# Decoder layer: attention, convolution mixing of context, quantised gated feed-forward

A Trainium2 kernel in raw Bass, and a series of changes to it. Each change is traced through the code, then its result is given.

The attention part runs one round per batch element, two rounds to a trip of the hardware loops, with separate instruction streams for the queues and engines that are ordered by counting semaphores alone. `load` brings a batch into `x_in`, the Vector engine takes its statistics in `row_stats`, GpSimd turns them into `rstd` in `norm`, and `normalise` writes `x_n`, which the Tensor engine transposes in the "X" jobs. Jobs share G = 3 PSUM banks: `g_full` counts finished jobs, the Scalar engine's `high` and the Vector engine's `low` drain all but the "O" jobs into fp16 high and low parts (`low` alone drains an "O" job, into `x_out`), and `g_free` hands the banks back. Meanwhile the scores, exponentials and value products of the current batch run, and GpSimd forms pairwise products of context for the second part. `mixer` then overlaps convolution, two layer norms, int8 rounding and a gated feed-forward over NH = 32 blocks.

## The inputs

The reference program's inputs, by name, type and shape:

~~~text
x: float32 [16, 256, 512]
ctx_2048: float32 [16, 256, 512]
L0_attn_q_w: float32 [512, 512]
L0_attn_q_b: float32 [512]
L0_attn_k_w: float32 [512, 512]
L0_attn_k_b: float32 [512]
L0_attn_v_w: float32 [512, 512]
L0_attn_v_b: float32 [512]
L0_attn_o_w: float32 [512, 512]
L0_attn_o_b: float32 [512]
L0_xattn_ssm_kernel: float32 [32, 512]
L0_xattn_D: float32 [32]
L0_ffn_w_gate_up: float32 [2816, 512]
L0_ffn_w_down: float32 [512, 1408]
~~~

## The kernel

This version passes the check below. Parts that the changes do not touch are left out, as marked.

~~~python
from contextlib import ExitStack
import concourse.bass as bass
from concourse import mybir
F32 = mybir.dt.float32
F32R = mybir.dt.float32r
F16 = mybir.dt.float16
BF16 = mybir.dt.bfloat16
ALU = mybir.AluOpType
ACT = mybir.ActivationFunctionType
AX_X = mybir.AxisListType.X
P = 128
B, S, D = 16, 256, 512
TT, DT = S // P, D // P
H, HD = 16, 32
HPT = P // HD
SCALE = 1.0 / HD ** 0.5
EPS_LN = 1e-5
PCOL = 3 * P
VW = HD + 1
VP = HD + 2
NH, HJ = 32, 8
LT = D // P
HB = 8
PAIRS = HJ * (HJ + 1) // 2
WRAP = HJ + HJ // 2
PM = LT
NQ = 2 * NH
TAPS = D + P
I_FF = 1408
CH = [(0, 512), (512, 512), (1024, 384)]
IT = I_FF // P
QMAX, EPS_Q = 127.0, 1e-8
FAR = 3.0e38
UP = 64.0
MAGIC = 1.5 * 2.0 ** 23
def reached(eng, sem, value):
    if not isinstance(value, int) or value > 0:
        eng.wait_ge(sem, value)
def shifted(tile, n, d0, nd):
# ... lines 40 to 43 left out
    return bass.AP(ap.tensor, ap.offset + d0 * HB, dims)
def alone(eng, sem):
    eng.wait_ge(sem, 1)
ROUND = [("QK", 0, 1, 0, 1), ("QK", 1, 1, 2, 3), ("QK", 2, 1, 4, 5), ("QK", 3, 1, 6, 7), ("A", 0, -1, 8, 8), ("V", 0, 1, 8, 9),
         ("A", 1, -1, 10, 10), ("V", 1, 1, 10, 11), ("X", 0, 2, 12, 12), ("X", 1, 2, 13, 13),
         ("O", 0, -1, 13, 14), ("O", 1, -1, 14, 15)]
G = 3
# ... lines 51 to 53 left out
JOBS_END = [("A", 0, -1, 0, 0), ("A", 1, -1, 0, 0), ("O", 0, -1, 0, 0), ("O", 1, -1, 0, 0)]
LOOP0, LOOP1 = 2, B - 2
PAIRS_HIGH = (8, 12, 15, 3)
def round_jobs(i):
    return [j for j in ROUND if not isinstance(i, int) or 0 <= i + j[2] < B and (i, j[0]) != (0, "V")]
# ... lines 59 to 62 left out
def jobs_before(i):
    return count_before(i, len)
def hi_before(i):
    return count_before(i, lambda jobs: sum(j[0] != "O" for j in jobs))
def first_bank(i):
    return jobs_before(i if isinstance(i, int) else LOOP0) % G
def x_before(i):
    n_o = 2 if not isinstance(i, int) or i > 1 else 0
    return jobs_before(i) - n_o
def decoder(nc, x, ctxr, kerpad, dvec, wqT, wkT, wvT, woT, bq, bk, bv, bo, w1, w2, eye, anti, mask, out):
    x1d = nc.dram_tensor("x_after_attention", (B, S, D), F32, kind="Internal").ap()
    kvd = nc.dram_tensor("kv_pairs", (NQ, P, 2 * PM * PAIRS * HB), F16, kind="Internal").ap()
    tapd = nc.dram_tensor("taps", (NH, 2, TAPS), F16, kind="Internal").ap()
    with ExitStack() as top:
        eye_f = top.enter_context(nc.sbuf_tensor("eye_f", [P, P], F32))
        eye_b = top.enter_context(nc.sbuf_tensor("eye_b", [P, P], BF16))
        w_raw = [top.enter_context(nc.sbuf_tensor(f"w_raw{p}", [P, DT, D], F32)) for p in range(2)]
# ... lines 80 to 84 left out
def attention(nc, ctx, x, wqT, wkT, wvT, woT, bq, bk, bv, bo, w1, eye, mask, x1d, eye_f, eye_b, w_raw,
              ctxr, kerpad, dvec, kvd, tapd):
    sb = lambda n, s, d: ctx.enter_context(nc.sbuf_tensor(n, s, d))
    ps = lambda n, s, d: ctx.enter_context(nc.psum_tensor(n, s, d))
    sem = lambda n: ctx.enter_context(nc.semaphore(n))
    w_hi = [sb(f"w{n}_hi", [P, DT, D], F16) for n in "qkvo"]
    w_lo = [sb(f"w{n}_lo", [P, DT, D], F16) for n in "qkvo"]
    mask_f = sb("mask_f", [P, S], F32)
    masked = [sb(f"masked{p}", [P, PCOL], F32) for p in range(2)]
    bq_s, bk_s = sb("bq_s", [P, DT], F32), sb("bk_s", [P, DT], F32)
    bv_b, bo_b = sb("bv_b", [P, D], F32), sb("bo_b", [P, D], F32)
    half_neg = sb("half_neg", [P, TT], F32)
    eps = sb("eps", [P, TT], F32)
    raw = [w_raw[n % 2][:] for n in range(4)]
    bq_raw = sb("bq_raw", [P, DT], F32)
    x_in = sb("x_in", [P, TT, D + 1], F32)
    x_n = sb("x_n", [P, TT, D + 1], F32)
    x_res = sb("x_res", [P, TT, D], F32)
    x_out = sb("x_out", [P, TT, D], F32)
    stats = sb("stats", [P, TT, 6], F32)
    mv = sb("mv", [P, TT, 2], F32)
    var_e = sb("var_e", [P, TT], F32)
    rstd = sb("rstd", [P, TT], F32)
    xT_hi = [sb(f"xT_hi{p}", [P, DT, S], F16) for p in range(2)]
    xT_lo = [sb(f"xT_lo{p}", [P, DT, S], F16) for p in range(2)]
    q_hi, q_lo = sb("q_hi", [P, DT, S], F16), sb("q_lo", [P, DT, S], F16)
# ... lines 111 to 139 left out
    small_done = sem("small_done")
    ones_set = sem("ones_set")
    started = sem("started")
    x_loaded = sem("x_loaded")
    res_loaded = sem("res_loaded")
    res_biased = sem("res_biased")
    stats_done = sem("stats_done")
    var_done = sem("var_done")
    rstd_done = sem("rstd_done")
    raw_stats = sem("raw_stats")
    xn_done = sem("xn_done")
    g_full = sem("g_full")
    g_hi = sem("g_hi")
    g_free = sem("g_free")
    stacked = sem("stacked")
    s_full = sem("s_full")
    max_done = sem("max_done")
    exp_done = sem("exp_done")
    t_full = sem("t_full")
# ... lines 159 to 174 left out
    SMALLS = [(bq_raw[:], bq), (bk_s[:], bk), (mask_f[:, S - P:], mask), (bv_b[:], bv.broadcast_to([P, D])), (bo_b[:], bo.broadcast_to([P, D]))]
    SMALL = len(SMALLS)
# ... lines 177 to 179 left out
            for r, (q, k) in enumerate(((q_hi, k_hi), (q_hi, k_lo), (q_lo, k_hi))):
                yield q_st[p][HD * r:HD * r + HD, j], q[rows]
                yield k_st[p][HD * r:HD * r + HD, j], k[rows]
    with nc.Block() as block:
        @block.sync
        def _(sp):
            def load(i):
                alone(sp, started)
                reached(sp, xn_done, i * TT)
                sp.dma_start(x_in[:, :, 0:D], x[bass.ds(i, 1)].rearrange("a (t p) d -> p (a t) d", p=P)).then_inc(x_loaded, 16)
            def load_weights(n, w):
                reached(sp, w_split, n - 1)
                sp.dma_start(raw[n], w.rearrange("(t p) o -> p t o", p=P)).then_inc(w_in[n], 16)
            def stack(i, p, before):
                alone(sp, started)
                sp.wait_ge(g_free, before)
                for dst, src in stack_parts(p):
                    sp.dma_start(dst, src).then_inc(stacked, 16)
            def residual(i):
                sp.dma_start(x_res[:], x[bass.ds(i, 1)].rearrange("a (t p) d -> p (a t) d", p=P)).then_inc(res_loaded, 16)
            def store(i, done):
                alone(sp, started)
                sp.wait_ge(g_free, done)
                sp.dma_start(x1d[bass.ds(i, 1)].rearrange("a (t p) d -> p (a t) d", p=P), x_out[:]).then_inc(x_stored, 16)
            def load_ctx(i, k):
                alone(sp, started)
# ... lines 206 to 226 left out
            def body(i, p):
                jobs = round_jobs(i)
                first, last = isinstance(i, int) and i == 0, isinstance(i, int) and i == B - 1
                if has(jobs, "X"):
                    load(i + 2)
                if not first:
                    load_ctx(i, 1)
                    store_pairs(i - 1, 2)
                load_ctx(i, 2)
                if not first:
                    store_pairs(i - 1, 3)
                if has(jobs, "QK"):
                    k = 1 + max(n for n, j in enumerate(jobs) if j[0] == "QK")
                    stack(i + 1, 1 - p, jobs_before(i) + k)
                load_ctx(i, 3)
                store_pairs(i, 0)
                if not last:
                    load_ctx(i + 1, 0)
                store_pairs(i, 1)
                if has(jobs, "O"):
                    store(i - 1, jobs_before(i) + len(jobs))
                residual(i)
# ... lines 249 to 269 left out
        def _(pool):
            nc.gpsimd.memset(tap_f[:, TAPS - 1:TAPS], 0.0)
            for p in range(2):
                nc.gpsimd.memset(v_hi[p][:, :, :, HD:VP], UP).then_inc(ones_set, 1)
                nc.gpsimd.memset(v_lo[p][:, :, :, HD:VP], 0.0).then_inc(ones_set, 1)
            def norm(i):
                pool.wait_ge(stats_done, i + 1)
                nc.gpsimd.tensor_tensor(var_e[:], mv[:, :, 1], eps[:], ALU.add).then_inc(var_done, 1)
                pool.wait_ge(var_done, i + 1)
                nc.gpsimd.tensor_tensor(rstd[:], var_e[:], half_neg[:], ALU.pow).then_inc(rstd_done, 1)
            def value_bias(i, p, g):
                pool.wait_ge(att_done, i * HPT + g + 1)
                a = att[p][:, :, g * P:(g + 1) * P]
                nc.gpsimd.tensor_tensor(a, a, bv_b[:, None, g * P:(g + 1) * P].broadcast_to([P, TT, P]),
                                        ALU.add).then_inc(attb_done, 1)
            def pairs(i, k):
                q, c, f, w = i * 4 + k, c_in[k % 2], kv_f[k % 2], HJ * HB
                pool.wait_ge(ctx_in[k % 2], 16 * (i * 2 + k // 2 + 1))
                reached(pool, kv_low, q - 1)
                nc.gpsimd.tensor_tensor(f[:, :, 0:4 * w].rearrange("p m (d c) -> p m d c", d=4),
                                        c[:, :, None, 0:w].broadcast_to([P, PM, 4, w]), shifted(c, PM, 0, 4), ALU.mult)
                nc.gpsimd.tensor_tensor(f[:, :, 4 * w:], c[:, :, 0:w // 2], c[:, :, w // 2:w], ALU.mult).then_inc(kv_made, 1)
            def pairs_low(i, k):
                pool.wait_ge(kv_high, i * 4 + k + 1)
                nc.gpsimd.tensor_tensor(kv_s[k % 2][:, 1], kv_f[k % 2][:], kv_s[k % 2][:, 0], ALU.subtract).then_inc(kv_low, 1)
            norm(0)
            norm(1)
            pool.wait_ge(taps_in, 48)
            nc.gpsimd.tensor_tensor(tap_f[:, P - 1:P], tap_f[:, P - 1:P], tap_d[:], ALU.add).then_inc(taps_made, 1)
            pool.wait_ge(taps_high, 1)
            nc.gpsimd.tensor_tensor(tap_s[:, 1], tap_f[:], tap_s[:, 0], ALU.subtract).then_inc(taps_low, 1)
            pool.wait_ge(small_in, 16 * SMALL)
            def body(i, p):
                jobs = round_jobs(i)
                first = isinstance(i, int) and i == 0
                if has(jobs, "O"):
                    value_bias(i - 1, 1 - p, HPT - 1)
                    pool.wait_ge(res_loaded, i * 16)
                    nc.gpsimd.tensor_tensor(x_res[:], x_res[:], bo_b[:, None, :].broadcast_to([P, TT, D]),
                                            ALU.add).then_inc(res_biased, 1)
                pairs(i, 0)
                if not first:
                    pairs_low(i - 1, 3)
                value_bias(i, p, 0)
                if has(jobs, "X"):
                    norm(i + 2)
                pairs(i, 1)
                pairs_low(i, 0)
                value_bias(i, p, 1)
                pairs(i, 2)
                pairs_low(i, 1)
                value_bias(i, p, 2)
                pairs(i, 3)
                pairs_low(i, 2)
# ... lines 324 to 336 left out
        def _(pe):
# ... lines 338 to 340 left out
            def split3(dst, lhs, rhs, t0=0, t1=DT):
# ... lines 342 to 346 left out
                return mm
            def job(i, p, n, k, jobs, step, bank, x_done):
                name, m, off, s0, s1 = jobs[k]
                if step == s0:
                    reached(pe, g_free, n - G + 1)
                if name == "X":
                    pe.wait_ge(xn_done, (i + off) * TT + m + 1)
                    for t in range(DT):
                        mm = nc.tensor.transpose(bank[:, t * P:(t + 1) * P], x_n[:, m, t * P:(t + 1) * P], eye_f[:])
                    mm.then_inc(g_full, 1)
                if name == "A":
                    pe.wait_ge(attb_done, (i + off + 1) * HPT)
                    for t in range(DT):
                        mm = nc.tensor.transpose(bank[:, t * P:(t + 1) * P], att[1 - p][:, m, t * P:(t + 1) * P], eye_f[:])
                    mm.then_inc(g_full, 1)
                if name == "QK":
                    q = (p + off) % 2
# ... lines 364 to 370 left out
                    if step == s1:
                        mm.then_inc(g_full, 1)
                if name == "V":
                    q = (p + off) % 2
                    mm = split3(bank[:], lambda t: (xT_hi[q][:, t, m * P:(m + 1) * P], xT_lo[q][:, t, m * P:(m + 1) * P]),
                                lambda t: (w_hi[2][:, t, :], w_lo[2][:, t, :]), *share(step, s0, s1))
                    if step == s1:
                        mm.then_inc(g_full, 1)
                if name == "O":
                    if step == s0:
# ... lines 381 to 384 left out
                    if step == s1:
                        mm.then_inc(g_full, 1)
            def scores(hn, h, p):
                reached(pe, max_done, hn - 1)
# ... lines 389 to 422 left out
            def body(i, p):
                jobs, n0, bank0 = round_jobs(i), jobs_before(i), first_bank(i)
                first = isinstance(i, int) and i == 0
                pe.wait_ge(stacked, (i + 1) * (24 * 16))
                for s in range(H):
                    hn = i * H + s
                    scores(hn, s, p)
                    if s >= 2 or not first:
                        turn(hn - 2, (s - 2) % H)
                    for k, j in enumerate(jobs):
                        if j[3] <= s <= j[4]:
                            job(i, p, n0 + k, k, jobs, s, g_ps[(bank0 + k) % G], x_before(i))
                    if s == 3:
                        pe.wait_ge(g_free, n0 - 2)
                        if first:
                            pe.wait_ge(ones_set, 4)
                    if s >= 3 or not first:
                        values(hn - 3, (s - 3) % H, i * HPT + (s - 3) // HPT, p if s >= 3 else 1 - p)
# ... lines 441 to 456 left out
        def _(act):
            def high(i, p, n, job, bank):
                name, m, off, _, _ = job
                if name == "O":
                    return
                q = (p + off) % 2
                act.wait_ge(g_full, n + 1)
                if name == "X":
                    ins = nc.scalar.copy(xT_hi[q][:, :, m * P:(m + 1) * P], bank[:].rearrange("p (t c) -> p t c", t=DT))
                if name == "A":
                    ins = nc.scalar.copy(aT_hi[:, m], bank[:].rearrange("p (t c) -> p t c", t=DT))
                if name == "QK":
                    if m == 0:
                        reached(act, stacked, (i + off) * (24 * 16))
                    nc.scalar.activation(q_hi[:, m, :], bank[:, 0:S], ACT.Identity, bias=bq_s[:, m:m + 1])
                    ins = nc.scalar.activation(k_hi[:, m, :], bank[:, S:2 * S], ACT.Identity, bias=bk_s[:, m:m + 1])
                if name == "V":
                    ins = nc.scalar.copy(v_hi[q][:, m, :, 0:HD], bank[:].rearrange("p (h c) -> p h c", h=H))
                ins.then_inc(g_hi, 1)
            def exps(hn, h):
                act.wait_ge(max_done, hn + 1)
                reached(act, t_full, hn - 1)
                for t, (at, w) in enumerate(((0, P), (P, S))):
                    ins = nc.scalar.activation(prob[h % 2][:, at:at + w], masked[h % 2][:, at:at + w], ACT.Exp,
                                               bias=negmax[:, h % 2, t:t + 1], scale=-1.0)
                ins.then_inc(exp_done, 1)
            def prob_high(hn, h):
                act.wait_ge(t_full, hn + 1)
                reached(act, pv_done, hn - 1)
                nc.scalar.copy(pT_hi[h % 2][:], t_ps[h % 2][:, 0:PCOL]).then_inc(phi_done, 1)
            def pairs_high(i, k):
                act.wait_ge(kv_made, i * 4 + k + 1)
                reached(act, kv_stored[k % 2], 16 * (i * 2 + k // 2))
                nc.scalar.copy(kv_s[k % 2][:, 0], kv_f[k % 2][:]).then_inc(kv_high, 1)
            def weights_high(n):
                act.wait_ge(*((wq_scaled, 1) if n == 0 else (w_in[n], 16)))
                if n < 2:
                    nc.scalar.copy(w_hi[n][:], raw[n]).then_inc(w_hi_done, 1)
                else:
                    nc.scalar.activation(w_hi[n][:], raw[n], ACT.Copy, scale=UP).then_inc(w_hi_done, 1)
            act.dma_start(eye_f[:], eye).then_inc(eye_in, 16)
            for dst, src in SMALLS:
                act.dma_start(dst, src).then_inc(small_in, 16)
            weights_high(0)
            weights_high(1)
            act.wait_ge(eye_in, 16)
            act.wait_ge(small_in, 16 * SMALL)
            nc.scalar.copy(eye_b[:], eye_f[:])
            nc.scalar.mul(bq_s[:], bq_raw[:], SCALE).then_inc(small_done, 1)
            for k, j in enumerate(JOBS0):
                if k == TT:
                    weights_high(2)
                high(0, 0, k, j, g_ps[k % G])
            weights_high(3)
            act.wait_ge(taps_made, 1)
            nc.scalar.copy(tap_s[:, 0], tap_f[:]).then_inc(taps_high, 1)
            def body(i, p):
                jobs, n0, bank0 = round_jobs(i), jobs_before(i), first_bank(i)
                for s in range(H + 1):
                    hn = i * H + s
                    for k, j in enumerate(jobs):
                        if j[4] == s - 1:
                            high(i, p, n0 + k, j, g_ps[(bank0 + k) % G])
                    if s < H:
                        if s >= 2 or not (isinstance(i, int) and i == 0):
                            prob_high(hn - 2, (s - 2) % H)
                        exps(hn, s)
                    if s == PAIRS_HIGH[3] and not (isinstance(i, int) and i == 0):
                        pairs_high(i - 1, 3)
                    for k in range(3):
                        if s == PAIRS_HIGH[k]:
                            pairs_high(i, k)
            for i in range(LOOP0):
                body(i, i % 2)
            with act.Fori(LOOP0, LOOP1 - 1, 2) as i:
                body(i, 0)
                body(i + 1, 1)
# ... lines 534 to 542 left out
        def _(dve):
            def low(i, p, n, job, bank, h):
                name, m, off, _, _ = job
                q = (p + off) % 2
                if name == "O":
                    dve.wait_ge(g_full, n + 1)
                    dve.wait_ge(res_biased, i + off + 1)
                    reached(dve, x_stored, (i + off) * 16)
                    nc.vector.scalar_tensor_tensor(out=x_out[:, m, :], in0=bank[:], scalar=1.0 / UP, in1=x_res[:, m, :],
                                                   op0=ALU.mult, op1=ALU.add).then_inc(g_free, 1)
                    return
                dve.wait_ge(g_hi, h + 1)
# ... lines 555 to 563 left out
                    ins = nc.vector.scalar_tensor_tensor(out=k_lo[:, m, :], in0=bank[:, S:2 * S], scalar=bk_s[:, m:m + 1],
                                                         in1=k_hi[:, m, :], op0=ALU.add, op1=ALU.subtract)
                if name == "V":
                    ins = nc.vector.tensor_tensor(v_lo[q][:, m, :, 0:HD], bank[:].rearrange("p (h c) -> p h c", h=H),
                                                  v_hi[q][:, m, :, 0:HD], ALU.subtract)
                ins.then_inc(g_free, 1)
            def row_stats(i):
                dve.wait_ge(x_loaded, 16 * (i + 1))
                for t in range(TT):
                    ins = nc.vector.bn_stats(stats[:, t, :], x_in[:, t, 0:D])
                ins.then_inc(raw_stats, 1)
                alone(dve, raw_stats)
                dve.wait_ge(raw_stats, i + 1)
                for t in range(TT):
                    ins = nc.vector.bn_aggr(mv[:, t, :], stats[:, t, :])
                ins.then_inc(stats_done, 1)
            def normalise(i, after):
                dve.wait_ge(rstd_done, i + 1)
                reached(dve, g_full, after)
                for t in range(TT):
                    nc.vector.tensor_scalar(x_n[:, t, :], x_in[:, t, :], mv[:, t, 0:1], rstd[:, t:t + 1],
                                            ALU.subtract, ALU.mult).then_inc(xn_done, 1)
            def maxima(hn, h):
                for count in (hn + 1, hn - 1):
                    if not isinstance(count, int):
                        dve.lower_val(count)
                alone(dve, small_done)
                dve.wait_ge(s_full, hn + 1)
                reached(dve, exp_done, hn - 1)
                for t, (at, w) in enumerate(((0, P), (P, S))):
                    ins = nc.vector.tensor_tensor_reduce(masked[h % 2][:, at:at + w], s_ps[h % 2][:, at:at + w], mask_f[:, S - w:S],
                                                         -1.0, FAR, ALU.add, ALU.min, negmax[:, h % 2, t:t + 1])
                ins.then_inc(max_done, 1)
            def prob_low(hn, h):
                dve.wait_ge(phi_done, hn + 1)
                nc.vector.tensor_tensor(pT_lo[h % 2][:], t_ps[h % 2][:, 0:PCOL], pT_hi[h % 2][:],
                                        ALU.subtract).then_inc(plo_done, 1)
            def divide(gn, g, p):
                dve.wait_ge(pv_done, (gn + 1) * HPT)
# ... lines 603 to 606 left out
                for t in range(TT):
                    ins = nc.vector.tensor_tensor(
                        att[p][:, t, g * P:(g + 1) * P].rearrange("p (h c) -> p h c", h=HPT), o[:, t, :, 0:HD],
                        rsum[:, g % 2, t, :].unsqueeze(2).broadcast_to([P, HPT, HD]), ALU.mult)
                ins.then_inc(att_done, 1)
            def weights_low(n):
                dve.wait_ge(w_hi_done, n + 1)
                if n < 2:
                    nc.vector.tensor_tensor(w_lo[n][:], raw[n], w_hi[n][:], ALU.subtract).then_inc(w_split, 1)
                else:
                    nc.vector.scalar_tensor_tensor(out=w_lo[n][:], in0=raw[n], scalar=UP, in1=w_hi[n][:],
                                                   op0=ALU.mult, op1=ALU.subtract).then_inc(w_split, 1)
            nc.vector.memset(half_neg[:], -0.5)
            nc.vector.memset(x_in[:, :, D:], 0.0)
            nc.vector.memset(mask_f[:, 0:S - P], 0.0)
            nc.vector.memset(eps[:], EPS_LN)
            row_stats(0)
            dve.wait_ge(w_in[0], 16)
            nc.vector.tensor_scalar(raw[0], raw[0], SCALE, None, ALU.mult).then_inc(wq_scaled, 1)
            normalise(0, 0)
            weights_low(0)
            weights_low(1)
            dve.wait_ge(small_done, 1)
            for k, j in enumerate(JOBS0):
                if k == TT:
                    row_stats(1)
                    normalise(1, TT)
                    weights_low(2)
                low(0, 0, k, j, g_ps[k % G], k)
            weights_low(3)
            def body(i, p):
                jobs, n0, h0, bank0 = round_jobs(i), jobs_before(i), hi_before(i), first_bank(i)
                first = isinstance(i, int) and i == 0
                for s in range(H + 1):
                    hn = i * H + s
                    if s % HPT == 3 and (s > 3 or not first):
                        g = (s // HPT - 1) % HPT
                        divide(i * HPT + s // HPT - 1, g, p if s > 3 else 1 - p)
                    if s < H:
                        maxima(hn, s)
                    for k, j in enumerate(jobs):
                        if j[4] == s - 1:
                            low(i, p, n0 + k, j, g_ps[(bank0 + k) % G], h0 + his(jobs, k))
                    if s < H and (s >= 2 or not first):
                        prob_low(hn - 2, (s - 2) % H)
                    if s == 8 and has(jobs, "X"):
                        row_stats(i + 2)
                    if s == 10 and has(jobs, "X"):
                        normalise(i + 2, x_before(i))
            for i in range(LOOP0):
                body(i, i % 2)
            with dve.Fori(LOOP0, LOOP1 - 1, 2) as i:
                body(i, 0)
                body(i + 1, 1)
            for i in range(LOOP1, B):
                body(i, i % 2)
            for s in (H, H + 1):
                prob_low((B - 1) * H + s - 2, s - 2)
# ... lines 665 to 668 left out
def mixer(nc, ctx, x1d, kvd, tapd, w1, w2, out, eye_f, eye_b, w_raw):
    sb = lambda n, s, d: ctx.enter_context(nc.sbuf_tensor(n, s, d))
    ps = lambda n, s, d: ctx.enter_context(nc.psum_tensor(n, s, d))
    sem = lambda n: ctx.enter_context(nc.semaphore(n))
# ... lines 673 to 707 left out
    def load_conv(sp, h, p):
# ... lines 709 to 714 left out
        sp.dma_start(kv[p][:].rearrange("p g a m c -> p g (a m c)"),
                     kvd[bass.ds(h * 2, 2)].rearrange("g p c -> p g c")).then_inc(kv_loaded[p], 16)
    def load_res(sp, h):
        alone(sp, started)
# ... lines 719 to 762 left out
    TURN = [(f_ps[1][:].bitcast(BF16), 8, IT - 8), (b_ps[:], 0, 8)]
# ... lines 764 to 772 left out
    with nc.Block() as block:
        @block.sync
        def _(sp):
            def body(r, p, loop=False):
                if live(r + 1, loop):
                    load_conv(sp, r + 1, 1 - p)
                if live(r + 2, loop):
                    load_prep(sp, r + 2, p)
                if live(r, loop) and not (isinstance(r, int) and r == 0):
                    load_res(sp, r)
                if live(r - 3, loop):
                    alone(sp, started)
                    sp.wait_ge(out_done, r - 2)
                    for half in range(2):
                        sp.dma_start(tokens(out, r - 3, half), y_out[half * 64:half * 64 + 64, :]).then_inc(out_stored, 16)
# ... lines 788 to 790 left out
        def _(pe):
# ... lines 792 to 814 left out
            def mixed(h, p):
                pe.wait_ge(yT_done, (h + 1) * LT)
                reached(pe, down_done, h - 2)
                pe.wait_ge(qt_done, h + 2 if not (isinstance(h, int) and h == NH - 1) else NH)
                for t in range(LT):
                    mm = nc.tensor.transpose(a_ps[:, t * P:(t + 1) * P], yT[p][:, t, :], eye_f[:])
# ... lines 821 to 849 left out
            def project_down(h, part):
                pe.wait_ge(hiT_done, h * 2 + part + 1)
                t0, n = TURN[part][1:]
                if part == 0:
                    pe.wait_ge(x2_done, min(h + 3, NH) if isinstance(h, int) else h + 3)
                    reached(pe, down_done, h)
                for t in range(t0, t0 + n):
# ... lines 857 to 860 left out
            def body(r, p, loop=False):
                conv_live, ffn_live, down_live = live(r, loop), live(r - 2, loop), live(r - 3, loop)
                if conv_live:
                    conv(r, p, 0)
                if ffn_live:
                    gate_up(r - 2, 0, (0,))
                if conv_live:
                    conv(r, p, 1)
                if down_live:
                    hidden_turned(r - 3, 0)
                    hidden_turned(r - 3, 1)
                if live(r - 1, loop):
                    mixed(r - 1, 1 - p)
                if ffn_live:
                    gate_up(r - 2, 0, (1,))
                    gate_up(r - 2, 1, (0,))
                if down_live:
                    project_down(r - 3, 0)
                if ffn_live:
                    gate_up(r - 2, 1, (1,))
                if down_live:
                    project_down(r - 3, 1)
                if ffn_live:
                    gate_up(r - 2, 2)
                if conv_live:
                    conv(r, p, 2)
                if live(r + 1, loop):
                    queries(r + 1)
                if conv_live:
                    conv(r, p, 3, (0,))
                if live(r - 1, loop):
                    tokens_turned(r - 1)
                if conv_live:
                    conv(r, p, 3, (1,))
            rounds(pe, body)
        @block.scalar
        def _(act):
            def normalise(h, p):
                act.wait_ge(shift2_done, h + 1)
                reached(act, qt_full, h)
                nc.scalar.activation(x_q[:], x_ln[p][:], ACT.Identity, bias=shift2[:, 0:1], scale=rstd2[:, 0:1]).then_inc(xq_done, 1)
            def center(h, p):
                act.wait_ge(mv3_done, h + 1)
                nc.scalar.activation(x_c[:], x2[p][:], ACT.Identity, bias=mv3[:, 0:1], scale=-1.0).then_inc(xc_done, 1)
            def round_tokens(h):
                act.wait_ge(xmul_done, h + 1)
                nc.scalar.activation(x_t[:], x_c[:], ACT.Copy, bias=MAGIC, scale=x_mul[:, 0:1]).then_inc(xt_done, 1)
                act.wait_ge(xt_done, h + 1)
                reached(act, xi_full, h)
                nc.scalar.activation(x_i[:], x_t[:], ACT.Copy, bias=-MAGIC).then_inc(xi_done, 1)
            def round_hidden(h):
                def scaled(c):
# ... lines 913 to 915 left out
                    nc.scalar.activation(hid_t[:, at:at + w], hid[:, at:at + w], ACT.Copy, bias=MAGIC,
                                         scale=sh_inv[:, 0:1]).then_inc(ht_done, 1)
                def whole(c):
                    at, w = CH[c]
                    act.wait_ge(ht_done, h * 3 + c + 1)
                    reached(act, hi_full, h * 2 - 1 if c == 2 else h * 2)
                    nc.scalar.activation(hid_i[:, at:at + w], hid_t[:, at:at + w], ACT.Copy, bias=-MAGIC).then_inc(hi_done, 1)
                scaled(0)
                scaled(1)
# ... lines 925 to 933 left out
            def queries_out(h, p):
# ... lines 935 to 937 left out
                for a in range(2):
                    nc.scalar.copy(qT[p][:, :, a, 0:64], q[:, :, a])
                    ins = nc.scalar.copy(qT[p][:, :, a, 64:96], q[:, :, a, 0:32])
                ins.then_inc(qt_done, 1)
            def tokens_out(h):
                act.wait_ge(xi_full, h + 1)
                reached(act, f_full, h * 6)
                nc.scalar.copy(xiT[:], b_ps[:, 0:D].rearrange("p (t c) -> p t c", t=DT)).then_inc(xiT_done, 1)
            def silus(h, p, c):
                at, w = CH[c]
                act.wait_ge(gate_done, h * 3 + c + 1)
                reached(act, hid_done, h * 3 + c - 2)
                nc.scalar.activation(silu[:, at:at + w], gate[:, at:at + w], ACT.Silu, scale=sx[p][:, 0:1]).then_inc(silu_done, 1)
            normalise(0, 0)
            queries_out(0, 0)
# ... lines 953 to 956 left out
            def body(r, p, loop=False):
                ffn_live = live(r - 2, loop)
                if live(r - 3, loop):
                    hidden_out(r - 3, 0)
                    hidden_out(r - 3, 1)
                if ffn_live:
                    silus(r - 2, p, 0)
                if live(r + 1, loop):
                    normalise(r + 1, 1 - p)
                if ffn_live:
                    silus(r - 2, p, 1)
                if live(r - 1, loop):
                    center(r - 1, 1 - p)
                if ffn_live:
                    silus(r - 2, p, 2)
                if live(r - 1, loop):
                    round_tokens(r - 1)
                if live(r + 1, loop):
                    queries_out(r + 1, 1 - p)
                if live(r - 1, loop):
                    tokens_out(r - 1)
                if ffn_live:
                    round_hidden(r - 2)
                    hold(r - 2, p)
            rounds(act, body)
        @block.gpsimd
        def _(pool):
            def inv_std(done, h, mv, var, var_done, rstd, rstd_done):
                pool.wait_ge(done, h + 1)
                nc.gpsimd.tensor_tensor(var[:], mv[:, 1:2], eps2[:], ALU.add).then_inc(var_done, 1)
                pool.wait_ge(var_done, h + 1)
                nc.gpsimd.tensor_tensor(rstd[:], var[:], half_neg2[:], ALU.pow).then_inc(rstd_done, 1)
            def tree(h, p, lt):
                n, w = h * LT + lt + 1, HJ * HB
                pool.wait_ge(prod_done, n)
                pr = prod[lt % 2]
                nc.gpsimd.tensor_tensor(tree4[:], pr[:, :, 0:4 * w], pr[:, :, 4 * w:8 * w], ALU.add).then_inc(t4_done, 1)
                pool.wait_ge(t4_done, n)
                nc.gpsimd.tensor_tensor(tree2[:], tree4[:, :, 0:2 * w], tree4[:, :, 2 * w:4 * w], ALU.add).then_inc(t2_done, 1)
                pool.wait_ge(t2_done, n)
                if lt == 0:
# ... lines 998 to 1000 left out
            def outs(h):
                pool.wait_ge(down_done, h + 1)
                pool.wait_ge(hold_done, h + 1)
                reached(pool, out_stored, h * 32)
                nc.gpsimd.tensor_tensor(y_out[:], down[:], x2_held[:], ALU.add).then_inc(out_done, 1)
            def hiddens(h, c):
                at, w = CH[c]
                pool.wait_ge(silu_done, h * 3 + c + 1)
                pool.wait_ge(up_done, h * 3 + c + 1)
                reached(pool, ht_done, h * 3 + c - 2)
                nc.gpsimd.tensor_tensor(hid[:, at:at + w], silu[:, at:at + w], up[:, at:at + w], ALU.mult).then_inc(hid_done, 1)
            def first_norm(h):
                inv_std(mv2_done, h, mv2, var2, var2_done, rstd2, rstd2_done)
                count = h + 1
                if not isinstance(h, int):
                    pool.lower_val(count)
                alone(pool, rstd2_done)
                pool.wait_ge(rstd2_done, count)
                nc.gpsimd.tensor_scalar(shift2[:], mv2[:, 0:1], rstd2[:, 0:1], -1.0, ALU.mult, ALU.mult).then_inc(shift2_done, 1)
            first_norm(0)
            def body(r, p, loop=False):
                conv_live, ffn_live = live(r, loop), live(r - 2, loop)
                if live(r + 1, loop):
                    first_norm(r + 1)
                if conv_live:
                    tree(r, p, 0)
                if ffn_live:
                    hiddens(r - 2, 0)
                if live(r - 1, loop):
                    inv_std(mv3_done, r - 1, mv3, var3, var3_done, rstd3, rstd3_done)
                if ffn_live:
                    hiddens(r - 2, 1)
                if conv_live:
                    tree(r, p, 1)
                if ffn_live:
                    hiddens(r - 2, 2)
                if live(r - 3, loop):
                    outs(r - 3)
                if conv_live:
                    tree(r, p, 2)
                    tree(r, p, 3)
            rounds(pool, body)
        @block.vector
        def _(dve):
            def stats(x, st, st_done):
                nc.vector.bn_stats(st[:], x[:]).then_inc(st_done, 1)
            def aggregate(h, st, st_done, mv, mv_done):
                count = h + 1
                if not isinstance(h, int):
                    dve.lower_val(count)
                alone(dve, st_done)
                dve.wait_ge(st_done, count)
                nc.vector.bn_aggr(mv[:], st[:]).then_inc(mv_done, 1)
            def ln_stats(h, p):
                dve.wait_ge(ln_loaded[p], 16 * (h + 2 - p))
                stats(x_ln[p], st2, st2_done)
            def products(h, p, lt):
# ... lines 1058 to 1073 left out
                nc.vector.tensor_tensor(o_slots[:, :, 32:60:9, :], y5.rearrange("p a (i b) -> p a i b", b=HB),
                                        q[:, :, w // 2:w].rearrange("p a (i b) -> p a i b", b=HB), ALU.mult)
                nc.vector.tensor_tensor(o[:, :, 60 * HB:], y5, q[:, :, 0:w // 2], ALU.mult).then_inc(prod_done, 1)
            def hidden_max(h, c):
                at, w = CH[c]
# ... lines 1079 to 1081 left out
            def hidden_scale(h, p):
                dve.wait_ge(hmax3_done, 3 * (h + 1))
                nc.vector.tensor_reduce(hmax[:], hmax3[:], AX_X, ALU.max).then_inc(hmax_done, 1)
                dve.wait_ge(hmax_done, h + 1)
                nc.vector.tensor_scalar(sh[:], hmax[:], sx[p][:, 0:1], QMAX * EPS_Q, ALU.mult, ALU.max).then_inc(sh_done, 1)
                dve.wait_ge(sh_done, h + 1)
                nc.vector.reciprocal(sh_rec[:], sh[:]).then_inc(shr_done, 1)
                dve.wait_ge(shr_done, h + 1)
                nc.vector.tensor_scalar(sh_inv[:], sx[p][:], sh_rec[:, 0:1], QMAX, ALU.mult, ALU.mult).then_inc(shi_done, 1)
            def second_residual(h, p):
                dve.wait_ge(yt_full, h + 1)
# ... lines 1093 to 1098 left out
            def token_most(h):
                dve.wait_ge(amax_done, h + 1)
                dve.wait_ge(rstd3_done, h + 1)
                nc.vector.tensor_scalar(vmax[:], amax[:], rstd3[:, 0:1], QMAX * EPS_Q, ALU.mult, ALU.max).then_inc(vmax_done, 1)
            def token_scale(h, p):
                dve.wait_ge(vmax_done, h + 1)
                nc.vector.reciprocal(v_rec[:], vmax[:]).then_inc(vrec_done, 1)
                nc.vector.tensor_scalar(sx[p][:], vmax[:], 1.0 / QMAX, None, ALU.mult).then_inc(sx_done, 1)
                dve.wait_ge(vrec_done, h + 1)
                nc.vector.tensor_scalar(x_mul[:], rstd3[:], v_rec[:, 0:1], -QMAX, ALU.mult, ALU.mult).then_inc(xmul_done, 1)
            def down_scaled(h):
                dve.wait_ge(d_full, h + 1)
                reached(dve, out_done, h)
                nc.vector.scalar_tensor_tensor(out=down[:], in0=a_ps[:], scalar=sh[:, 0:1], in1=s2_b[:],
                                               op0=ALU.mult, op1=ALU.mult).then_inc(down_done, 1)
            def gates_scaled(h, c):
                at, w = CH[c]
                dve.wait_ge(f_full, h * 6 + 2 * c + 1)
                reached(dve, silu_done, h * 3 + c - 2)
                nc.vector.tensor_tensor(gate[:, at:at + w], f_ps[0][:, 0:w], s1_b[:, at:at + w], ALU.mult).then_inc(gate_done, 1)
            def ups_scaled(h, c):
                at, w = CH[c]
                dve.wait_ge(f_full, h * 6 + 2 * c + 2)
                reached(dve, hid_done, h * 3 + c - 2)
                nc.vector.tensor_tensor(up[:, at:at + w], f_ps[1][:, 0:w], s1_b[:, I_FF + at:I_FF + at + w],
                                        ALU.mult).then_inc(up_done, 1)
            ln_stats(0, 0)
            aggregate(0, st2, st2_done, mv2, mv2_done)
            def body(r, p, loop=False):
                conv_live, ffn_live = live(r, loop), live(r - 2, loop)
                if conv_live:
                    products(r, p, 0)
                if live(r + 1, loop):
                    ln_stats(r + 1, 1 - p)
                if ffn_live:
                    gates_scaled(r - 2, 0)
                if live(r + 1, loop):
                    aggregate(r + 1, st2, st2_done, mv2, mv2_done)
                if conv_live:
                    products(r, p, 1)
                if live(r - 1, loop):
                    second_residual(r - 1, 1 - p)
                if ffn_live:
                    ups_scaled(r - 2, 0)
                if live(r - 1, loop):
                    dve.wait_ge(x2_done, r)
                    stats(x2[1 - p], st3, st3_done)
                if ffn_live:
                    gates_scaled(r - 2, 1)
                if live(r - 1, loop):
                    aggregate(r - 1, st3, st3_done, mv3, mv3_done)
                if ffn_live:
                    ups_scaled(r - 2, 1)
                    hidden_max(r - 2, 0)
                if live(r - 1, loop):
                    token_max(r - 1)
                if live(r - 3, loop):
                    down_scaled(r - 3)
                if live(r - 1, loop):
                    token_most(r - 1)
                if ffn_live:
                    gates_scaled(r - 2, 2)
                    ups_scaled(r - 2, 2)
                if live(r - 1, loop):
                    token_scale(r - 1, 1 - p)
                if ffn_live:
                    hidden_max(r - 2, 1)
                if conv_live:
                    products(r, p, 2)
                if ffn_live:
                    hidden_max(r - 2, 2)
                    hidden_scale(r - 2, p)
                if conv_live:
                    products(r, p, 3)
            rounds(dve, body)
def ffn_weights(nc, w1, w2, w1T, w2T, s1_b, s2_b, half_neg2, eps2,
                eye_f, eye_b, w_raw, OT1, OT2, first_loads):
    with ExitStack() as ctx:
        sb = lambda n, s, d: ctx.enter_context(nc.sbuf_tensor(n, s, d))
        ps = lambda n, s, d: ctx.enter_context(nc.psum_tensor(n, s, d))
        sem = lambda n: ctx.enter_context(nc.semaphore(n))
# ... lines 1180 to 1304 left out
def kernel(**inputs):
# ... lines 1306 to 1309 left out
    T = lambda w: np.ascontiguousarray(w.T)
# ... lines 1311 to 1328 left out
    args = [nc.dram_tensor(n, v.shape, mybir.dt.from_np(v.dtype), kind="ExternalInput").ap() for n, v in arrays.items()]
    out = nc.dram_tensor("out_0", (B, S, D), F32, kind="ExternalOutput").ap()
# ... lines 1331 to 1334 left out
~~~

## The check

Each version is built for the chip and then run in the instruction-level simulator with its race detector on. The run must end, and the outputs must be finite and agree with the reference within bounds. A version can fail by a data race (a PSUM bank conflict among them), a semaphore race, a deadlock, NaN or inf, wrong values, a read of memory that it has not written, or a refusal by the build. The simulator fills memory that was never written with NaN and refuses most reads of bytes that still belong to an earlier tile.

## Change 1, to the kernel above

~~~diff
--- before.py
+++ after.py
@@ -97,8 +97,10 @@
     eps = sb("eps", [P, TT], F32)
     raw = [w_raw[n % 2][:] for n in range(4)]
     bq_raw = sb("bq_raw", [P, DT], F32)
-    x_in = sb("x_in", [P, TT, D + 1], F32)
-    x_n = sb("x_n", [P, TT, D + 1], F32)
+    x_in_odd = sb("x_in", [P, TT * D + 1], F32)
+    x_n_odd = sb("x_n", [P, TT * D + 1], F32)
+    x_in = x_in_odd[:, 0:TT * D].rearrange("p (t d) -> p t d", t=TT)
+    x_n = x_n_odd[:, 0:TT * D].rearrange("p (t d) -> p t d", t=TT)
     x_res = sb("x_res", [P, TT, D], F32)
     x_out = sb("x_out", [P, TT, D], F32)
     stats = sb("stats", [P, TT, 6], F32)
@@ -186,7 +188,7 @@
             def load(i):
                 alone(sp, started)
                 reached(sp, xn_done, i * TT)
-                sp.dma_start(x_in[:, :, 0:D], x[bass.ds(i, 1)].rearrange("a (t p) d -> p (a t) d", p=P)).then_inc(x_loaded, 16)
+                sp.dma_start(x_in, x[bass.ds(i, 1)].rearrange("a (t p) d -> p (a t) d", p=P)).then_inc(x_loaded, 16)
             def load_weights(n, w):
                 reached(sp, w_split, n - 1)
                 sp.dma_start(raw[n], w.rearrange("(t p) o -> p t o", p=P)).then_inc(w_in[n], 16)
@@ -570,7 +572,7 @@
             def row_stats(i):
                 dve.wait_ge(x_loaded, 16 * (i + 1))
                 for t in range(TT):
-                    ins = nc.vector.bn_stats(stats[:, t, :], x_in[:, t, 0:D])
+                    ins = nc.vector.bn_stats(stats[:, t, :], x_in[:, t, :])
                 ins.then_inc(raw_stats, 1)
                 alone(dve, raw_stats)
                 dve.wait_ge(raw_stats, i + 1)
@@ -617,7 +619,7 @@
                     nc.vector.scalar_tensor_tensor(out=w_lo[n][:], in0=raw[n], scalar=UP, in1=w_hi[n][:],
                                                    op0=ALU.mult, op1=ALU.subtract).then_inc(w_split, 1)
             nc.vector.memset(half_neg[:], -0.5)
-            nc.vector.memset(x_in[:, :, D:], 0.0)
+            nc.vector.memset(x_in_odd[:, TT * D:], 0.0)
             nc.vector.memset(mask_f[:, 0:S - P], 0.0)
             nc.vector.memset(eps[:], EPS_LN)
             row_stats(0)
@@ -1011,11 +1013,7 @@
                 nc.gpsimd.tensor_tensor(hid[:, at:at + w], silu[:, at:at + w], up[:, at:at + w], ALU.mult).then_inc(hid_done, 1)
             def first_norm(h):
                 inv_std(mv2_done, h, mv2, var2, var2_done, rstd2, rstd2_done)
-                count = h + 1
-                if not isinstance(h, int):
-                    pool.lower_val(count)
-                alone(pool, rstd2_done)
-                pool.wait_ge(rstd2_done, count)
+                pool.wait_ge(rstd2_done, h + 1)
                 nc.gpsimd.tensor_scalar(shift2[:], mv2[:, 0:1], rstd2[:, 0:1], -1.0, ALU.mult, ALU.mult).then_inc(shift2_done, 1)
             first_norm(0)
             def body(r, p, loop=False):
~~~

The change packs x_in and x_n into flat tiles with one spare column at the end, so normalise handles D columns per row, and first_norm waits on rstd2_done directly with h + 1. Two things are to be checked: whether every access through the x_in and x_n views reaches the intended columns, and whether the remaining wait in first_norm orders the write of rstd2 before its read.

`x_in_odd` has TT * D + 1 = 1025 columns. The view takes columns 0 to 1023 and splits them into row 0 (0–511) and row 1 (512–1023). `load` fills both rows, `bn_stats` reads `x_in[:, t, :]`, and `normalise` reads those 512 columns and writes the same columns of `x_n`. `job` transposes DT = 4 blocks of 128 columns from row m, again 512. The two `tensor_scalar` outputs are disjoint, and none of these accesses reaches column 1024. An even count of 512 admits the 2-port mode; the Trainium skill's page "VectorE: DVE Perf Modes" warns there of overlapping operands, and `x_in` and `x_n` are separate tensors.

In `first_norm`, the `ALU.pow` instruction of `inv_std` writes `rstd2` and raises `rstd2_done` by one per call, to h + 1 in call h. `pool.wait_ge(rstd2_done, h + 1)` asks for the same number that `count` held, so the `tensor_scalar` into `shift2` starts after that write has completed. The dropped `alone` asked only for 1, which h + 1 includes. `inv_std` already passes `h + 1` to `wait_ge` directly.

Verdict: it passes the check.

Result: the version passed the check.

## Change 2, to the kernel above

This one passes the check and is taken as given; a later change starts from it.

~~~diff
--- before.py
+++ after.py
@@ -95,10 +95,13 @@
     bv_b, bo_b = sb("bv_b", [P, D], F32), sb("bo_b", [P, D], F32)
     half_neg = sb("half_neg", [P, TT], F32)
     eps = sb("eps", [P, TT], F32)
+    minus_one = sb("minus_one", [P, TT], F32)
+    shift = sb("shift", [P, TT], F32)
+    mean_n = sb("mean_n", [P, TT], F32)
     raw = [w_raw[n % 2][:] for n in range(4)]
     bq_raw = sb("bq_raw", [P, DT], F32)
-    x_in = sb("x_in", [P, TT, D + 1], F32)
-    x_n = sb("x_n", [P, TT, D + 1], F32)
+    x_in = sb("x_in", [P, TT, D], F32)
+    x_n = sb("x_n", [P, TT, D], F32)
     x_res = sb("x_res", [P, TT, D], F32)
     x_out = sb("x_out", [P, TT, D], F32)
     stats = sb("stats", [P, TT, 6], F32)
@@ -146,6 +149,8 @@
     stats_done = sem("stats_done")
     var_done = sem("var_done")
     rstd_done = sem("rstd_done")
+    mean_done = sem("mean_done")
+    shift_done = sem("shift_done")
     raw_stats = sem("raw_stats")
     xn_done = sem("xn_done")
     g_full = sem("g_full")
@@ -186,7 +191,7 @@
             def load(i):
                 alone(sp, started)
                 reached(sp, xn_done, i * TT)
-                sp.dma_start(x_in[:, :, 0:D], x[bass.ds(i, 1)].rearrange("a (t p) d -> p (a t) d", p=P)).then_inc(x_loaded, 16)
+                sp.dma_start(x_in[:], x[bass.ds(i, 1)].rearrange("a (t p) d -> p (a t) d", p=P)).then_inc(x_loaded, 16)
             def load_weights(n, w):
                 reached(sp, w_split, n - 1)
                 sp.dma_start(raw[n], w.rearrange("(t p) o -> p t o", p=P)).then_inc(w_in[n], 16)
@@ -276,7 +281,11 @@
                 pool.wait_ge(stats_done, i + 1)
                 nc.gpsimd.tensor_tensor(var_e[:], mv[:, :, 1], eps[:], ALU.add).then_inc(var_done, 1)
                 pool.wait_ge(var_done, i + 1)
+                nc.gpsimd.tensor_tensor(mean_n[:], mv[:, :, 0], minus_one[:], ALU.mult).then_inc(mean_done, 1)
                 nc.gpsimd.tensor_tensor(rstd[:], var_e[:], half_neg[:], ALU.pow).then_inc(rstd_done, 1)
+                pool.wait_ge(mean_done, i + 1)
+                pool.wait_ge(rstd_done, i + 1)
+                nc.gpsimd.tensor_tensor(shift[:], mean_n[:], rstd[:], ALU.mult).then_inc(shift_done, 1)
             def value_bias(i, p, g):
                 pool.wait_ge(att_done, i * HPT + g + 1)
                 a = att[p][:, :, g * P:(g + 1) * P]
@@ -473,6 +482,12 @@
                 if name == "V":
                     ins = nc.scalar.copy(v_hi[q][:, m, :, 0:HD], bank[:].rearrange("p (h c) -> p h c", h=H))
                 ins.then_inc(g_hi, 1)
+            def normalise(i, after):
+                act.wait_ge(shift_done, i + 1)
+                reached(act, g_full, after)
+                for t in range(TT):
+                    nc.scalar.activation(x_n[:, t, :], x_in[:, t, :], ACT.Identity, bias=shift[:, t:t + 1],
+                                         scale=rstd[:, t:t + 1]).then_inc(xn_done, 1)
             def exps(hn, h):
                 act.wait_ge(max_done, hn + 1)
                 reached(act, t_full, hn - 1)
@@ -498,15 +513,17 @@
             for dst, src in SMALLS:
                 act.dma_start(dst, src).then_inc(small_in, 16)
             weights_high(0)
+            normalise(0, 0)
             weights_high(1)
             act.wait_ge(eye_in, 16)
             act.wait_ge(small_in, 16 * SMALL)
             nc.scalar.copy(eye_b[:], eye_f[:])
             nc.scalar.mul(bq_s[:], bq_raw[:], SCALE).then_inc(small_done, 1)
             for k, j in enumerate(JOBS0):
+                high(0, 0, k, j, g_ps[k % G])
                 if k == TT:
+                    normalise(1, TT)
                     weights_high(2)
-                high(0, 0, k, j, g_ps[k % G])
             weights_high(3)
             act.wait_ge(taps_made, 1)
             nc.scalar.copy(tap_s[:, 0], tap_f[:]).then_inc(taps_high, 1)
@@ -521,6 +538,8 @@
                         if s >= 2 or not (isinstance(i, int) and i == 0):
                             prob_high(hn - 2, (s - 2) % H)
                         exps(hn, s)
+                    if s == 10 and has(jobs, "X"):
+                        normalise(i + 2, x_before(i))
                     if s == PAIRS_HIGH[3] and not (isinstance(i, int) and i == 0):
                         pairs_high(i - 1, 3)
                     for k in range(3):
@@ -570,7 +589,7 @@
             def row_stats(i):
                 dve.wait_ge(x_loaded, 16 * (i + 1))
                 for t in range(TT):
-                    ins = nc.vector.bn_stats(stats[:, t, :], x_in[:, t, 0:D])
+                    ins = nc.vector.bn_stats(stats[:, t, :], x_in[:, t, :])
                 ins.then_inc(raw_stats, 1)
                 alone(dve, raw_stats)
                 dve.wait_ge(raw_stats, i + 1)
@@ -617,20 +636,18 @@
                     nc.vector.scalar_tensor_tensor(out=w_lo[n][:], in0=raw[n], scalar=UP, in1=w_hi[n][:],
                                                    op0=ALU.mult, op1=ALU.subtract).then_inc(w_split, 1)
             nc.vector.memset(half_neg[:], -0.5)
-            nc.vector.memset(x_in[:, :, D:], 0.0)
+            nc.vector.memset(minus_one[:], -1.0)
             nc.vector.memset(mask_f[:, 0:S - P], 0.0)
             nc.vector.memset(eps[:], EPS_LN)
             row_stats(0)
             dve.wait_ge(w_in[0], 16)
             nc.vector.tensor_scalar(raw[0], raw[0], SCALE, None, ALU.mult).then_inc(wq_scaled, 1)
-            normalise(0, 0)
             weights_low(0)
             weights_low(1)
             dve.wait_ge(small_done, 1)
             for k, j in enumerate(JOBS0):
                 if k == TT:
                     row_stats(1)
-                    normalise(1, TT)
                     weights_low(2)
                 low(0, 0, k, j, g_ps[k % G], k)
             weights_low(3)
@@ -651,8 +668,6 @@
                         prob_low(hn - 2, (s - 2) % H)
                     if s == 8 and has(jobs, "X"):
                         row_stats(i + 2)
-                    if s == 10 and has(jobs, "X"):
-                        normalise(i + 2, x_before(i))
             for i in range(LOOP0):
                 body(i, i % 2)
             with dve.Fori(LOOP0, LOOP1 - 1, 2) as i:
~~~

## Change 3, on top of change 2

This one passes the check and is taken as given; a later change starts from it.

~~~diff
--- before.py
+++ after.py
@@ -596,12 +596,6 @@
                 for t in range(TT):
                     ins = nc.vector.bn_aggr(mv[:, t, :], stats[:, t, :])
                 ins.then_inc(stats_done, 1)
-            def normalise(i, after):
-                dve.wait_ge(rstd_done, i + 1)
-                reached(dve, g_full, after)
-                for t in range(TT):
-                    nc.vector.tensor_scalar(x_n[:, t, :], x_in[:, t, :], mv[:, t, 0:1], rstd[:, t:t + 1],
-                                            ALU.subtract, ALU.mult).then_inc(xn_done, 1)
             def maxima(hn, h):
                 for count in (hn + 1, hn - 1):
                     if not isinstance(count, int):
~~~

## Change 4, on top of change 1

~~~diff
--- before.py
+++ after.py
@@ -583,7 +583,8 @@
                 dve.wait_ge(rstd_done, i + 1)
                 reached(dve, g_full, after)
                 for t in range(TT):
-                    nc.vector.tensor_scalar(x_n[:, t, :], x_in[:, t, :], mv[:, t, 0:1], rstd[:, t:t + 1],
+                    odd = slice(t * D, t * D + D + 1)
+                    nc.vector.tensor_scalar(x_n_odd[:, odd], x_in_odd[:, odd], mv[:, t, 0:1], rstd[:, t:t + 1],
                                             ALU.subtract, ALU.mult).then_inc(xn_done, 1)
             def maxima(hn, h):
                 for count in (hn + 1, hn - 1):
~~~

The change makes normalise process D + 1 columns per row through x_in_odd and x_n_odd, so each slice takes in one column beyond its row. Two things are to be checked: whether column D of x_n_odd, which both slices write, holds the second row's value when job transposes it, and whether every column of x_in_odd that the slices read has been written by then.

`odd` is columns 0 to 512 for t = 0 and columns 512 to 1024 for t = 1. The first `tensor_scalar` writes column 512 of `x_n_odd` as its last element, with row 0's mean and `rstd`; the second writes it as its first element, with row 1's. `job` reads column 512 as the start of half m = 1, so the second write has to land last.

The waits of `normalise`, on `rstd_done` and `g_full`, stand before the `for t` loop. Each instruction raises `xn_done` when it completes, but the Vector engine waits on nothing between the two. The Trainium skill's page "VectorE: DVE Perf Modes" says that the drain after an instruction is no data-visibility fence, and that the tail of a tile just written can still be outstanding for the next instruction. Nothing orders the two writes of column 512.

The reads are covered: `load` fills columns 0 to 1023 of `x_in_odd`, ahead of `rstd_done` through `x_loaded` and `stats_done`, and the memset before `row_stats(0)` fills column 1024. The first call, `normalise(0, 0)`, already races on `x_n`.

Verdict: it fails with a data race.

Result: the version failed with a data race.

~~~text
RaceCondition: Single-core race (core 0)
WRITE(x_n) without proper synchronization with prior op WRITE(x_n) which is DVE instruction #10, but this WRITE is only synchronized with DVE instructions through #8.
Prior Instruction I-4987 : DVE TensorScalarPtr wait:S[rstd_done]>=1 out=[dt.float32@x_n_set:[[1025, 128], [1, 513]]] in=[dt.float32@x_in_set:[[1025, 128], [1, 513]], dt.float32@mv_set:[[4, 128], [1, 1]], dt.float32@rstd_set:[[2, 128], [1, 1]]] op0=AluOpType.subtract reverse0=False op1=AluOpType.mult reverse1=False apply_transpose=False is_tensor_scalar_addr=False is_scalar_tensor_tensor=False is_tensor_tensor_scan=False negate_second_output=False  update:S[xn_done]++1
[cut]
~~~

## Change 5, on top of change 3

~~~diff
--- before.py
+++ after.py
@@ -520,10 +520,9 @@
             nc.scalar.copy(eye_b[:], eye_f[:])
             nc.scalar.mul(bq_s[:], bq_raw[:], SCALE).then_inc(small_done, 1)
             for k, j in enumerate(JOBS0):
+                if k == TT:
+                    weights_high(2)
                 high(0, 0, k, j, g_ps[k % G])
-                if k == TT:
-                    normalise(1, TT)
-                    weights_high(2)
             weights_high(3)
             act.wait_ge(taps_made, 1)
             nc.scalar.copy(tap_s[:, 0], tap_f[:]).then_inc(taps_high, 1)
~~~

The change edits the Scalar engine's JOBS0 loop, placing weights_high(2) before high at k == TT and taking out the call normalise(1, TT). Two things are to be checked: whether weights_high(2) in its new position can complete without waiting on work behind it, and whether the normalise calls that remain write x_n and raise xn_done as often as load and job require.

`weights_high(2)` waits for `w_in[2]` to reach 16. Its load, `load_weights` with n = 2, waits for `w_split` >= 1, which `weights_low(0)` raises after `weights_high(0)`. Both stand ahead of the `JOBS0` loops of their engines, so the new position waits on nothing behind it.

Each `normalise` call raises `xn_done` by TT = 2. `normalise(0, 0)` brings it to 2, and the Scalar engine's next call is `normalise(i + 2, x_before(i))` in `body(0, 0)` at s == 10, behind the whole `JOBS0` loop. The "X" entries of `ROUND` have offset 2, so batch 1 belongs to `JOBS0`. Its first half makes the Tensor engine wait for `xn_done` >= 1 * 2 + 0 + 1 = 3 and hold `g_full` there. The Scalar engine stops in `high` at `act.wait_ge(g_full, n + 1)` for that job and never reaches `body`.

The missing counts also close a second circle: `load(2)` needs `xn_done` >= 4, while `normalise(2, ...)` needs `shift_done` 3, hence `stats_done` 3, hence `x_loaded` 48 from `load(2)`.

Verdict: it deadlocks.

Result: the version deadlocked.

~~~text
DeadlockException: Deadlock detected!
simulate(): machine quiescent with 29 timeline(s) still parked — deadlock:
  core 0 I-1036: parked on DeviceAcquire { device: Engine { engine: PE, component: WAIT_STAGE }, role: OTHER, parts: DeviceParts { mask: 65535, mode: 0 } }
  core 0 I-1036: parked on SemWait { wait: SyncWait { sync_type: semaphore, id: 122, ant_name: Some("xn_done"), wait_mode: sem_ge_imm, wait_value: Some(3), wait_reg: None }, receive_overhead_ns: 29 }
  core 0 I-1037: parked on DeviceAcquire { device: Engine { engine: PE, component: WAIT_STAGE }, role: OTHER, parts: DeviceParts { mask: 65535, mode: 0 } }
  core 0 I-1038: parked on DeviceAcquire { device: Engine { engine: PE, component: WAIT_STAGE }, role: OTHER, parts: DeviceParts { mask: 65535, mode: 0 } }
[cut]
~~~
